# A change to a kernel

A Trainium2 kernel in raw Bass. Each change is traced through the code before it is run; then its result is given, and at the end why.

## The inputs

From the reference program:

~~~python
kernel_name = 'mk_cond_seq_d1_seqx_r4_0988b1'
~~~

The reference program's inputs, by name, type and shape:

~~~text
x: float32 [8, 512, 256]
itok_B_6_14: int32 [8]
L0_cond_ln_g: float32 [256]
L0_cond_ln_b: float32 [256]
L0_cond_subj_emb: float32 [32, 64]
L0_cond_hyp_w1: float32 [64, 128]
L0_cond_hyp_b1: float32 [128]
L0_cond_hyp_w2: float32 [128, 128]
L0_cond_hyp_b2: float32 [128]
L0_cond_sty_w1: float32 [128, 64]
L0_cond_sty_b1: float32 [64]
L0_cond_sty_w2: float32 [64, 512]
L0_cond_sty_b2: float32 [512]
L0_cond_router_w: float32 [256, 8]
L0_cond_exp_w1: float32 [8, 256, 1024]
L0_cond_exp_b1: float32 [8, 1024]
L0_cond_exp_w2: float32 [8, 1024, 256]
L0_cond_exp_b2: float32 [8, 256]
~~~

## The kernel

This version passes the check below. Parts that the changes do not touch are left out, as marked.

~~~python
from contextlib import ExitStack
import concourse.bass as bass
from concourse import mybir
F32 = mybir.dt.float32
F16 = mybir.dt.float16
I32 = mybir.dt.int32
ALU = mybir.AluOpType
ACT = mybir.ActivationFunctionType
AX_X = mybir.AxisListType.X
P = 128
B, T, D = 8, 512, 256
E, FF = 8, 1024
NSUBJ, SE, SH = 32, 64, 128
N = B * T
KD = D // P
FC = FF // P
JB = T // P
NJ = N // P
NBLK = E * NJ
NH = NBLK // P
TILES = (2 * N + E * (P - 1)) // P
ROWS = N + P + 8
HROW = D + E
WSCALE = 64.0
LN_EPS, T_EPS = 1e-5, 1e-8
UNIT = 2 * FF
UNITS = 2 * E
NSTAGE = 4
VEC_ROWS = 75
V_LNG, V_LNB, V_HB1, V_HB2, V_SB1, V_SB2 = 64, 66, 68, 69, 70, 71
C_ID, C_SLOT, C_NEGT, C_SLOTCOL, C_Q, C_DJ, C_DESC, C_TOK2, C_T128 = 0, 128, 256, 328, 400, 401, 405, 413, 415
C_END = C_T128 + 72
def moe_kernel(nc, x, ids, ln_g, ln_b, subj_emb, hyp_w1, hyp_b1, hyp_w2, hyp_b2, sty_w1, sty_b1,
               sty_w2, sty_b2, router_w, exp_w1, exp_b1, exp_w2, exp_b2, consts, consts16, out):
    h_dram = nc.dram_tensor("h_rows", (ROWS, HROW), F32).ap()
    x_v = x.rearrange("b (p j) d -> b p (j d)", j=JB)
    out_v = out[0:N, :].rearrange("(b p j) d -> b p (j d)", b=B, j=JB)
    h_v = h_dram[0:N, 0:D].rearrange("(b p j) d -> b p j d", b=B, j=JB)
    comb_v = h_dram[0:N, D:HROW].rearrange("(b p j) e -> b p j e", b=B, j=JB)
    w1_v = exp_w1.rearrange("e (k p) f -> e p k f", p=P)
    w2_v = exp_w2.rearrange("e (c p) d -> e p c d", p=P)
    def w_v(u):
        return (w2_v if u % 2 else w1_v)[u // 2]
    with ExitStack() as ctx:
        def sb(name, shape, dt=F32):
            return ctx.enter_context(nc.sbuf_tensor(name, shape, dt))
        def sem(name):
            return ctx.enter_context(nc.semaphore(name))
        whi = sb("whi", [P, UNITS * UNIT], F16)
        wlo = sb("wlo", [P, UNITS * UNIT], F16)
        stage = sb("stage", [P, NSTAGE, UNIT])
        cst = sb("cst", [P, C_END])
        c16 = sb("c16", [P, 2 * P], F16)
        xs = sb("xs", [P, 2, JB * D])
        xn = sb("xn", [P, 2, JB * D])
        hT = sb("hT", [P, 2, KD * T])
# ... lines 57 to 65 left out
        hTlo = xn[:, 0, D:2 * D].bitcast(F16).rearrange("p (a d) -> p a d", a=2)
        step16 = xn[:, 1, 0:2 * P].bitcast(F16).rearrange("p (a h s) -> p a h s", a=2, h=NH)
        junk = xn[:, 1, 2 * P:3 * P]
        hw1 = hrow[0:SE, 1, 0:SH]
        hw2 = hrow[:, 1, SH:2 * SH]
        sw1 = hrow[:, 1, 2 * SH:2 * SH + SH // 2]
        sw2 = hrow[0:SH // 2, 1, 320:320 + 2 * D]
        d1, d2, ex, oh1 = (hT[:, 1, i * NBLK:(i + 1) * NBLK] for i in range(4))
        tm = xn[:, 1, 3 * P:5 * P]
        csum, dstart = xn[:, 0, 2 * D:3 * D], xn[:, 0, 3 * D:4 * D]
        ones = xs[:, 0, 3 * D:4 * D]
        ge = xs[:, 1, 0:72 * E]
        vrows = sb("vrows", [P, P])
        vcol = sb("vcol", [P, VEC_ROWS])
        rw = sb("rw", [P, KD * E])
        idcol = sb("idcol", [B, 1], I32)
        se = sb("se", [B, SE])
# ... lines 83 to 92 left out
        lg = sb("lg", [P, NJ * E])
        selh = sb("selh", [P, NBLK + 1], F16)
        dsel = sb("dsel", [P, NBLK], F16)
        m8 = sb("m8", [P, 8, NJ])
# ... lines 97 to 111 left out
        banks = [ctx.enter_context(nc.psum_tensor(f"bank{i}", [P, 512], F32)) for i in range(8)]
# ... lines 113 to 122 left out
        slotrow = cst[:, C_SLOT:C_SLOT + P]
        desc = cst[:, C_DESC:C_DESC + E]
        qcol = cst[:, C_Q:C_Q + 1]
        upto = c16[:, 0:P]
        ones16 = c16[:, P:2 * P]
        s_cst, s_ids, s_se = sem("constants_loaded"), sem("ids_loaded"), sem("subjects_gathered")
        s_par = sem("parameters_loaded")
        s_x = [sem(f"x_loaded{i}") for i in range(2)]
        s_w = [sem(f"weights_staged{i}") for i in range(NSTAGE)]
        s_b2 = sem("b2_loaded")
        s_init = sem("out_initialised")
        s_zero = sem("zeros_ready")
        s_spare = sem("spare_rows_written")
        s_vz = sem("vector_rows_cleared")
        s_small_pe, s_small_v, s_small_a = sem("style_products"), sem("style_vector_steps"), sem("style_scalar_steps")
        s_lnv, s_sd = sem("token_stats"), sem("token_deviation")
        s_nrm = sem("token_norm_ready")
# ... lines 140 to 144 left out
        s_hrow, s_hst = sem("h_rows_copied"), [sem(f"h_rows_stored{i}") for i in range(2)]
        s_lgc = sem("logits_copied")
        s_v = sem("vector_chain")
        s_d, s_exp = sem("logits_less_max"), sem("router_exp")
        s_sel, s_cnt, s_ds, s_dp = sem("selection_ready"), sem("counts_done"), sem("selection_steps_ready"), sem("prefix_done")
        s_comb, s_combst = sem("combine_ready"), sem("combine_stored")
        s_whi, s_wlo = sem("w_hi_ready"), [sem(f"w_lo_ready{i}") for i in range(NSTAGE)]
        s_et = sem("tile_experts_ready")
        s_step, s_tab, s_tok = sem("slot_steps_ready"), sem("slot_table_done"), sem("slot_tokens_ready")
        s_gh = [sem(f"rows_gathered{i}") for i in range(2)]
        s_gt, s_hi, s_lo = sem("tile_transposed"), sem("tile_hi_ready"), sem("tile_lo_ready")
        s_hm, s_relu, s_split = sem("hidden_products"), sem("hidden_relu"), sem("hidden_split")
        s_ym, s_ys, s_yo = sem("y_products"), sem("y_biased"), sem("y_gated")
        s_gate, s_idx, s_sc = sem("gates_ready"), sem("scatter_index_ready"), sem("y_scattered")
        s_held = [sem("gather_waits_carried"), sem("scatter_waits_carried"), sem("modulation_waits_carried")]
        s_dv, s_fin = sem("vector_tile_chain"), sem("finished")
        def experts(engine, t):
            return nc.values_load_multi_w_load_instructions(
                etile[0:1, bass.ds(t, 6)], engines=[engine.engine], min_val=0, max_val=E - 1,
                skip_runtime_bounds_check_because="counts of 1 to E started experts, less 1")[1]
        whi_bytes, wlo_bytes = (w[:, :].bitcast(mybir.dt.uint8) for w in (whi, wlo))
        def weights(w_bytes, e, at, n):
            return w_bytes[:, bass.ds(e * (4 * UNIT) + 2 * at, 2 * n)].bitcast(F16)
        block = ctx.enter_context(nc.Block())
        @block.sync
        def _(sp_):
            sp_.dma_start(idcol[:, :], ids.rearrange("(b a) -> b a", a=1)).then_inc(s_ids, 16)
            sp_.dma_start(cst[:, :], consts).then_inc(s_cst, 16)
            sp_.dma_start(c16[:, :], consts16).then_inc(s_cst, 16)
            sp_.wait_ge(s_vz, 1)
            sp_.dma_start(vrows[0:64, :], exp_b1.rearrange("e (c p) -> (e c) p", p=P)).then_inc(s_par, 16)
            for at, v in ((V_LNG, ln_g), (V_LNB, ln_b), (V_HB1, hyp_b1), (V_HB2, hyp_b2), (V_SB2, sty_b2)):
                sp_.dma_start(vrows[at:at + v.shape[0] // P, :], v.rearrange("(r p) -> r p", p=P)).then_inc(s_par, 16)
            sp_.dma_start(vrows[V_SB1:V_SB1 + 1, 0:SH // 2], sty_b1.rearrange("(r p) -> r p", r=1)).then_inc(s_par, 16)
            sp_.dma_start(hw1[:, :], hyp_w1).then_inc(s_par, 16)
            sp_.dma_start(hw2[:, :], hyp_w2).then_inc(s_par, 16)
            sp_.dma_start(sw1[:, :], sty_w1).then_inc(s_par, 16)
            sp_.dma_start(sw2[:, :], sty_w2).then_inc(s_par, 16)
            sp_.dma_start(rw[:, :].rearrange("p (k e) -> p k e", k=KD), router_w.rearrange("(k p) e -> p k e", p=P)).then_inc(s_par, 16)
            def load_weights(g, slot):
                if not (isinstance(g, int) and g == 0):
                    sp_.wait_ge(s_wlo[slot], g)
                src = w_v(NSTAGE * g + slot)
                sp_.dma_start(stage[:, slot, :].rearrange("p (a n) -> p a n", a=src.shape[1]), src).then_inc(s_w[slot], 16)
            for slot in range(NSTAGE):
                load_weights(0, slot)
            load_weights(1, 0)
            load_weights(1, 1)
            def store_h(b, par):
                sp_.wait_ge(s_hrow, b + 1)
                sp_.dma_start(h_v[bass.ds(b, 1)].rearrange("b p j d -> (b p) j d"),
                              hrow[:, par, :].rearrange("p (j d) -> p j d", j=JB)).then_inc(s_hst[par], 16)
            with sp_.Fori(1, B // 2 - 1) as g:
                load_weights(g, 2)
                load_weights(g, 3)
                store_h(g * 2 - 2, 0)
                load_weights(g + 1, 0)
                load_weights(g + 1, 1)
                store_h(g * 2 - 1, 1)
            load_weights(B // 2 - 1, 2)
            load_weights(B // 2 - 1, 3)
            for b in range(B - 4, B):
                store_h(b, b % 2)
            sp_.wait_ge(s_comb, 1)
            for b in range(B):
                sp_.dma_start(comb_v[b], oh1[:, b * JB * E:(b + 1) * JB * E].rearrange("p (j e) -> p j e", e=E)).then_inc(s_combst, 16)
            for par in range(2):
                sp_.wait_ge(s_hst[par], 16 * (B // 2))
            sp_.dma_start(b2row[:, :], exp_b2.rearrange("e d -> (e d)").partition_broadcast(P)).then_inc(s_b2, 16)
        @block.gpsimd
        def _(gp):
            for b in range(2):
                gp.dma_start(xs[:, b, :], x_v[b]).then_inc(s_x[b], 16)
            gp.memset(vrows[:, :], 0.0).then_inc(s_vz, 1)
            gp.memset(zero[:, :], 0.0).then_inc(s_zero, 1)
            gp.wait_ge(s_ids, 16)
            gp.indirect_dma_start(out=se[:, :], out_offset=None, in_=subj_emb,
                                  in_offset=bass.IndirectOffsetOnAxis(ap=idcol[:, 0:1], axis=0)).then_inc(s_se, 16)
            gp.wait_ge(s_zero, 1)
            gp.dma_start(h_dram[N:N + P, :], zero[:, :]).then_inc(s_spare, 16)
# ... lines 225 to 227 left out
            def carry(t, kind):
                if not (isinstance(t, int) and t == 0):
                    gp.wait_ge(s_held[kind], t)
                gp.tensor_tensor(held_gp[:, kind:kind + 1], zero[0:1, 0:1], zero[0:1, 0:1], ALU.add).then_inc(s_held[kind], 1)
            def start_out(b, par):
                if isinstance(b, int):
                    gp.wait_ge(s_x[par], b // 2 * 16 + 16)
                else:
                    gp.wait_ge(s_x[par], (b - par) * 8 + 16)
                gp.dma_start(out_v[bass.ds(b, 1)].rearrange("b p n -> (b p) n"), xs[:, par, :]).then_inc(s_init, 16)
            def load_x(b, par):
                gp.wait_ge(s_xn, b - 1)
                gp.wait_ge(s_init, b * 16 - 16)
                gp.dma_start(xs[:, par, :], x_v[bass.ds(b, 1)].rearrange("b p n -> (b p) n")).then_inc(s_x[par], 16)
            def modulate(b, par):
                gp.wait_ge(s_mc, b + 1)
                carry(b, 2)
                for k in range(KD):
                    ins = gp.tensor_scalar(hT[:, par, k * T:(k + 1) * T], hT[:, par, k * T:(k + 1) * T],
                                           tnv[:, par, 3, k:k + 1], tnv[:, par, 5, k:k + 1], ALU.mult, ALU.add)
                ins.then_inc(s_h2, 1)
# ... lines 249 to 256 left out
                    load_x(b + 2, par)
            for b in range(B - 2, B):
                modulate(b - 2, b % 2)
                start_out(b, b % 2)
            modulate(B - 2, 0)
            modulate(B - 1, 1)
            def gather(t, par):
                gp.wait_ge(s_tok, t + 1)
                if not (isinstance(t, int) and t < 2):
                    gp.wait_ge(s_gate, t - 1)
                carry(t, 0)
                gp.indirect_dma_start(out=hg[:, par, :], out_offset=None, in_=h_dram,
                                      in_offset=bass.IndirectOffsetOnAxis(ap=idxg[par][:, 0:1], axis=0)).then_inc(s_gh[par], 16)
            def scatter(t, par):
                if not (isinstance(t, int) and t == 0):
                    gp.wait_ge(s_sc, t * 16)
                gp.tensor_copy(idxs[par][:, :], tok[:, bass.ds(t, 1)]).then_inc(s_idx, 1)
                gp.wait_ge(s_idx, t + 1)
                gp.wait_ge(s_yo, t + 1)
                carry(t, 1)
                gp.indirect_dma_start(out=out, out_offset=bass.IndirectOffsetOnAxis(ap=idxs[par][:, 0:1], axis=0),
                                      in_=yout[:, par, :], in_offset=None, compute_op=ALU.add).then_inc(s_sc, 16)
            gp.wait_ge(s_hst[0], 16 * (B // 2))
            gp.wait_ge(s_hst[1], 16 * (B // 2))
            gp.wait_ge(s_spare, 16 * 4)
            gp.wait_ge(s_combst, 16 * B)
            gp.wait_ge(s_init, 16 * B)
            for t in range(5):
                gather(t, t % 2)
            for t in range(2, 4):
                scatter(t - 2, t % 2)
                gather(t + 3, 1 - t % 2)
            with gp.Fori(4, TILES - 5, 2) as i:
# ... lines 290 to 298 left out
        def _(act):
            def style_softplus():
                act.wait_ge(s_small_v, 10)
                nc.scalar.activation(sp[:, 2, :], sp[:, 1, :], ACT.Exp).then_inc(s_small_a, 1)
                act.wait_ge(s_small_v, 11)
                nc.scalar.activation(sp[:, 4, :], sp[:, 3, :], ACT.Ln).then_inc(s_small_a, 1)
            def deviation(b, par):
                act.wait_ge(s_lnv, b + 1)
                nc.scalar.activation(lnv[:, par, 1, :], lnv[:, par, 0, :], ACT.Sqrt).then_inc(s_sd, 1)
            def normalise(b, par):
                act.wait_ge(s_nrm, b + 1)
                if not (isinstance(b, int) and b < 2):
                    act.wait_ge(s_tr, b - 1)
                for j in range(JB):
                    ins = nc.scalar.activation(xn[:, par, j * D:(j + 1) * D], xs[:, par, j * D:(j + 1) * D], ACT.Identity,
                                               bias=lnv[:, par, 3, j:j + 1], scale=lnv[:, par, 2, j:j + 1])
                ins.then_inc(s_xn, 1)
            def affine(b, par):
                act.wait_ge(s_tr, b + 1)
                if not (isinstance(b, int) and b < 2):
                    act.wait_ge(s_log, b - 1)
                for k in range(KD):
                    ins = nc.scalar.activation(hT[:, par, k * T:(k + 1) * T], bk_T[k][:, :], ACT.Identity,
                                               bias=vcol[:, V_LNB + k:V_LNB + k + 1], scale=vcol[:, V_LNG + k:V_LNG + k + 1])
                ins.then_inc(s_hT, 1)
            def time_deviation(b, par):
                act.wait_ge(s_tst, b + 1)
                nc.scalar.activation(tnv[:, par, 1, :], tnv[:, par, 0, :], ACT.Sqrt).then_inc(s_tsd, 1)
            def rows(b, par):
                act.wait_ge(s_back, b + 1)
                if not (isinstance(b, int) and b < 2):
                    act.wait_ge(s_hst[par], (b - par) * 8)
                for g in range(2):
                    ins = nc.scalar.activation(hrow[:, par, g * 512:(g + 1) * 512], bk_back[g][:, :], ACT.Copy)
                ins.then_inc(s_hrow, 1)
            def w_hi(g, slot):
                act.wait_ge(s_w[slot], 16 * g + 16)
                nc.scalar.activation(whi[:, bass.ds(g * (NSTAGE * UNIT) + slot * UNIT, UNIT)], stage[:, slot, :],
                                     ACT.Copy, scale=WSCALE).then_inc(s_whi, 1)
            deviation(0, 0)
            normalise(0, 0)
            deviation(1, 1)
            act.wait_ge(s_small_v, 1)
            affine(0, 0)
            normalise(1, 1)
            style_softplus()
            for slot in range(NSTAGE):
                w_hi(0, slot)
            with act.Fori(1, B // 2) as g:
                for par in range(2):
                    b = g * 2 + par
                    time_deviation(b - 2, par)
                    affine(b - 1, 1 - par)
                    deviation(b, par)
                    w_hi(g, 2 * par)
                    normalise(b, par)
                    w_hi(g, 2 * par + 1)
                    rows(b - 2, par)
            time_deviation(B - 2, 0)
            affine(B - 1, 1)
            time_deviation(B - 1, 1)
            rows(B - 2, 0)
            rows(B - 1, 1)
            act.wait_ge(s_d, 1)
            nc.scalar.activation(ex[:, :], d1[:, :], ACT.Exp).then_inc(s_exp, 1)
            def relu(t, half, b1_t):
                act.wait_ge(s_hm, 2 * t + half + 1)
                for c in range(4 * half, 4 * half + 4):
                    ins = nc.scalar.activation(hid32[:, c * P:(c + 1) * P], bk_hid[half][:, (c - 4 * half) * P:(c - 4 * half + 1) * P],
                                               ACT.Relu, bias=vcol[:, bass.ds(b1_t * FC + c, 1)], scale=1.0 / WSCALE)
                ins.then_inc(s_relu, 1)
            def tile_hi(t, par):
                act.wait_ge(s_gt, t + 1)
                nc.scalar.activation(hThi[:, par, :], bk_g[:, 0:D], ACT.Copy).then_inc(s_hi, 1)
            def gate_y(t, par):
                act.wait_ge(s_ys, t + 1)
                if not (isinstance(t, int) and t < 2):
                    act.wait_ge(s_sc, t * 16 - 16)
                nc.scalar.activation(yout[:, par, :], ysum[:, par, :], ACT.Copy, scale=gates[:, bass.ds(t, 1)]).then_inc(s_yo, 1)
            act.wait_ge(s_et, 1)
            def step(t, par, e):
                relu(t, 0, e)
                if not (isinstance(t, int) and t + 1 == TILES):
                    tile_hi(t + 1, 1 - par)
                if not (isinstance(t, int) and t < 2):
                    gate_y(t - 2, par)
                relu(t, 1, e)
# ... lines 386 to 394 left out
            for t in range(TILES - 3, TILES):
                step(t, t % 2, es[t - TILES + 5])
            for t in range(TILES, TILES + 2):
                gate_y(t - 2, t % 2)
        @block.tensor
        def _(pe):
            pe.wait_ge(s_cst, 32)
            def transposes(b, par):
                pe.wait_ge(s_xn, b + 1)
                if not (isinstance(b, int) and b == 0):
                    pe.wait_ge(s_hT, b)
                for k in range(KD):
                    for j in range(JB):
                        ins = nc.tensor.transpose(bk_T[k][:, j * P:(j + 1) * P], xn[:, par, j * D + k * P:j * D + (k + 1) * P], ident)
                ins.then_inc(s_tr, 1)
            def back(b, par):
                pe.wait_ge(s_h2, b + 1)
                if not (isinstance(b, int) and b == 0):
                    pe.wait_ge(s_hrow, b)
                for j in range(JB):
                    for k in range(KD):
                        at = (j % 2) * D + k * P
                        ins = nc.tensor.transpose(bk_back[j // 2][:, at:at + P], hT[:, par, k * T + j * P:k * T + (j + 1) * P], ident)
                ins.then_inc(s_back, 1)
                if not (isinstance(b, int) and b < 2):
                    pe.wait_ge(s_lgc, b - 1)
                for j in range(JB):
                    for k in range(KD):
                        ins = nc.tensor.matmul(bk_log[par][:, j * E:(j + 1) * E], hT[:, par, k * T + j * P:k * T + (j + 1) * P],
                                               rw[:, k * E:(k + 1) * E], start=(k == 0), stop=(k == KD - 1))
                ins.then_inc(s_log, 1)
            transposes(0, 0)
            pe.wait_ge(s_par, 16 * 12)
            nc.tensor.transpose(bk_small[:, 0:VEC_ROWS], vrows[0:VEC_ROWS, :], ident[0:VEC_ROWS, 0:VEC_ROWS]).then_inc(s_small_pe, 1)
            pe.wait_ge(s_se, 16)
            nc.tensor.transpose(bk_cnt[0:SE, 0:B], se[:, :], ident[0:B, 0:B]).then_inc(s_small_pe, 1)
            pe.wait_ge(s_small_v, 2)
            nc.tensor.matmul(bk_small[:, 0:B], hw1[:, :], sT[0:SE, 0, :], start=True, stop=True).then_inc(s_small_pe, 1)
            pe.wait_ge(s_small_v, 3)
            nc.tensor.matmul(bk_cnt[:, 0:B], hw2[:, :], sT[:, 1, :], start=True, stop=True).then_inc(s_small_pe, 1)
            pe.wait_ge(s_small_v, 4)
            nc.tensor.matmul(bk_small[0:SH // 2, 0:B], sw1[:, :], sT[:, 2, :], start=True, stop=True).then_inc(s_small_pe, 1)
            pe.wait_ge(s_small_v, 5)
            for c in range(4):
                ins = nc.tensor.matmul(bk_cnt[:, c * B:(c + 1) * B], sw2[:, c * P:(c + 1) * P], sT[0:SH // 2, 3, :], start=True, stop=True)
# ... lines 440 to 446 left out
                back(i - 1, 0)
                transposes(i + 1, 0)
                back(i, 1)
            transposes(B - 1, 1)
            back(B - 2, 0)
            back(B - 1, 1)
            pe.wait_ge(s_sel, 1)
            nc.tensor.matmul(bk_cnt[:, 0:NBLK], ones16, selh[:, 1:NBLK + 1], start=True, stop=True).then_inc(s_cnt, 1)
            pe.wait_ge(s_ds, 1)
            for h in range(NH):
                ins = nc.tensor.matmul(bk_small[:, h * P:(h + 1) * P], dsel[:, h * P:(h + 1) * P], upto, start=True, stop=True)
            ins.then_inc(s_dp, 1)
            def slot_table(t, par):
                if isinstance(t, int) and t < 3:
                    pe.wait_ge(s_step, t + 1)
                    if t > 0:
                        pe.wait_ge(s_tok, t)
                for h in range(NH):
                    ins = nc.tensor.matmul(bk_tab[:, 0:P + 2], step16[:, par, h, :], table[:, h, :], start=(h == 0), stop=(h == NH - 1))
                ins.then_inc(s_tab, 1)
            def tile_transpose(t, par):
                if isinstance(t, int):
                    pe.wait_ge(s_gh[par], 16 * (t // 2 + 1))
                else:
                    pe.wait_ge(s_gh[par], (t - par) * 8 + 16)
                for k in range(KD):
                    ins = nc.tensor.transpose(bk_g[:, k * P:(k + 1) * P], hg[:, par, k * P:(k + 1) * P], ident)
                ins.then_inc(s_gt, 1)
            def products(half, t, par, e, ty, par_y, e_y):
                yhalf = 1 - half
                if t is not None and half == 0:
                    pe.wait_ge(s_lo, t + 1)
                if t is None or not (isinstance(t, int) and t == 0):
                    pe.wait_ge(s_split, 2 * t + half - 1 if t is not None else 2 * ty + yhalf + 1)
                for i in range(4):
                    if t is not None:
# ... lines 483 to 503 left out
                    y_ins.then_inc(s_ym, 1)
            for t in range(3):
                slot_table(t, t % 2)
            pe.wait_ge(s_et, 1)
            pe.wait_ge(s_whi, UNITS)
            for slot in range(NSTAGE):
                pe.wait_ge(s_wlo[slot], len(range(slot, UNITS, NSTAGE)))
            def step(t, par, es):
                def tile(u):
                    return None if isinstance(u, int) and not 0 <= u < TILES else u
                products(0, tile(t), par, es[2], tile(t - 2), par, es[0])
                if tile(t + 1) is not None:
                    tile_transpose(t + 1, 1 - par)
                if tile(t + 3) is not None:
                    slot_table(t + 3, 1 - par)
                products(1, tile(t), par, es[2], tile(t - 1), 1 - par, es[1])
# ... lines 520 to 532 left out
        def _(ve):
            links = [0]
            def link(ins):
                links[0] += 1
                ins.then_inc(s_v, 1)
                ve.wait_ge(s_v, links[0])
            V = nc.vector
# ... lines 540 to 559 left out
            def token_norm(b, par, at):
                ve.wait_ge(s_sd, b + 1)
                V.reciprocal(lnv[:, par, 2, :], lnv[:, par, 1, :]).then_inc(s_vb, 1)
                ve.wait_ge(s_vb, at + 1)
                V.scalar_tensor_tensor(out=lnv[:, par, 3, :], in0=mv[:, par, :, 0], scalar=-1.0, in1=lnv[:, par, 2, :],
                                       op0=ALU.mult, op1=ALU.mult).then_inc(s_nrm, 1)
            def time_stats(b, par, at):
                ve.wait_ge(s_hT, b + 1)
                for k in range(KD):
                    ins = V.bn_stats(tns[:, k, :], hT[:, par, k * T:(k + 1) * T])
                ins.then_inc(s_vb, 1)
                ve.wait_ge(s_vb, at + 1)
                ve.memset(held_ve[:, :], 0.0)
                for k in range(KD):
                    ins = V.bn_aggr(tmv[:, par, k, :], tns[:, k, :])
                ins.then_inc(s_vb, 1)
                ve.wait_ge(s_vb, at + 2)
                V.tensor_scalar(tnv[:, par, 0, :], tmv[:, par, :, 1], T_EPS, None, ALU.add).then_inc(s_tst, 1)
            def modulation(b, par, at):
                ve.wait_ge(s_tsd, b + 1)
                V.reciprocal(tnv[:, par, 2, :], tnv[:, par, 1, :]).then_inc(s_vb, 1)
                ve.wait_ge(s_vb, at + 1)
                g_b = gam_v[:, bass.ds(b, 1), :].rearrange("p b k -> p (b k)")
                e_b = bet_v[:, bass.ds(b, 1), :].rearrange("p b k -> p (b k)")
                V.tensor_tensor(tnv[:, par, 3, :], tnv[:, par, 2, :], g_b, ALU.mult).then_inc(s_vb, 1)
                ve.wait_ge(s_vb, at + 2)
                V.tensor_tensor(tnv[:, par, 4, :], tmv[:, par, :, 0], tnv[:, par, 3, :], ALU.mult).then_inc(s_vb, 1)
                ve.wait_ge(s_vb, at + 3)
                V.tensor_tensor(tnv[:, par, 5, :], e_b, tnv[:, par, 4, :], ALU.subtract).then_inc(s_mc, 1)
            def copy_logits(b, par):
                ve.wait_ge(s_log, b + 1)
                V.tensor_copy(lg[:, bass.ds(b * JB * E, JB * E)], bk_log[par][:, 0:JB * E]).then_inc(s_lgc, 1)
            L = 8
            token_stats(0, 0, 0)
# ... lines 594 to 601 left out
            ve.wait_ge(s_small_pe, 3)
            V.tensor_scalar(sT[:, 1, :], bk_small[:, 0:B], vcol[:, V_HB1:V_HB1 + 1], 0.0, ALU.add, ALU.max).then_inc(s_small_v, 1)
            ve.wait_ge(s_small_pe, 4)
            V.tensor_scalar(sT[:, 2, :], bk_cnt[:, 0:B], vcol[:, V_HB2:V_HB2 + 1], None, ALU.add).then_inc(s_small_v, 1)
            ve.wait_ge(s_small_pe, 5)
            V.tensor_scalar(sT[0:SH // 2, 3, :], bk_small[0:SH // 2, 0:B], vcol[0:SH // 2, V_SB1:V_SB1 + 1], 0.0, ALU.add, ALU.max).then_inc(s_small_v, 1)
            ve.wait_ge(s_small_pe, 6)
            for c in range(4):
# ... lines 610 to 627 left out
            link(V.tensor_scalar(gam[:, :], sp[:, 5, :], T_EPS, None, ALU.add))
            def w_lo(g, slot):
                at = g * (NSTAGE * UNIT) + slot * UNIT
                ve.wait_ge(s_whi, g * NSTAGE + slot + 1)
                V.scalar_tensor_tensor(out=wlo[:, bass.ds(at, UNIT)], in0=stage[:, slot, :], scalar=WSCALE,
                                       in1=whi[:, bass.ds(at, UNIT)], op0=ALU.mult, op1=ALU.subtract).then_inc(s_wlo[slot], 1)
            w_lo(0, 0)
            w_lo(0, 1)
            with ve.Fori(1, B // 2) as g:
                for par in range(2):
# ... lines 638 to 644 left out
                    time_stats(b - 1, 1 - par, at + 6)
                    w_lo(g - 1 + par, first + 1)
                    copy_logits(b - 2, par)
            at = (B - 2) * L + 8
            modulation(B - 2, 0, at)
            time_stats(B - 1, 1, at + 3)
            modulation(B - 1, 1, at + 5)
            w_lo(B // 2 - 1, 2)
            copy_logits(B - 2, 0)
            w_lo(B // 2 - 1, 3)
            copy_logits(B - 1, 1)
            vb_end = at + 8
            def by_expert(a):
                return a.rearrange("p (j e) -> p j e", e=E)
            def over(a):
                return a.unsqueeze(2).broadcast_to([P, NJ, E])
            desc_b = desc.unsqueeze(1).broadcast_to([P, NJ, E])
            lg3, d13, d23, ex3, oh13, tm3 = (by_expert(a[:, :]) for a in (lg, d1, d2, ex, oh1, tm))
            ve.wait_ge(s_lgc, B)
            ve.wait_ge(s_init, 16 * B)
            link(V.memset(ones[:, :], 1.0))
            link(V.tensor_reduce(m8[:, 0, :], lg3, AX_X, ALU.max))
            V.tensor_tensor(d13, lg3, over(m8[:, 0, :]), ALU.subtract).then_inc(s_d, 1)
            ve.wait_ge(s_d, 1)
            link(V.scalar_tensor_tensor(out=tm3, in0=d13, scalar=0.0, in1=desc_b, op0=ALU.is_ge, op1=ALU.mult))
            link(V.tensor_reduce(m8[:, 1, :], tm3, AX_X, ALU.max))
            link(V.tensor_tensor(oh13, desc_b, over(m8[:, 1, :]), ALU.is_equal))
            link(V.scalar_tensor_tensor(out=d2[:, :], in0=oh1[:, :], scalar=-3e38, in1=d1[:, :], op0=ALU.mult, op1=ALU.add))
            link(V.tensor_reduce(m8[:, 2, :], d23, AX_X, ALU.max))
            link(V.tensor_tensor(tm3, d23, over(m8[:, 2, :]), ALU.is_ge))
            link(V.tensor_tensor(d23, tm3, desc_b, ALU.mult))
            link(V.tensor_reduce(m8[:, 3, :], d23, AX_X, ALU.max))
            link(V.tensor_tensor(tm3, desc_b, over(m8[:, 3, :]), ALU.is_equal))
            link(V.tensor_tensor(d2[:, :], tm[:, :], oh1[:, :], ALU.add))
            V.tensor_copy(selh[:, 1:NBLK + 1].rearrange("p (e j) -> p j e", e=E), d23).then_inc(s_sel, 1)
            ve.wait_ge(s_sel, 1)
            V.tensor_tensor(dsel[:, :], selh[:, 1:NBLK + 1], selh[:, 0:NBLK], ALU.subtract).then_inc(s_ds, 1)
            ve.wait_ge(s_exp, 1)
            link(V.tensor_reduce(m8[:, 4, :], ex3, AX_X, ALU.add))
            link(V.reciprocal(m8[:, 5, :], m8[:, 4, :]))
            link(V.tensor_tensor(ex3, ex3, over(m8[:, 5, :]), ALU.mult))
            link(V.tensor_tensor(tm[:, :], ex[:, :], d2[:, :], ALU.mult))
            link(V.tensor_reduce(m8[:, 6, :], tm3, AX_X, ALU.add))
            link(V.reciprocal(m8[:, 7, :], m8[:, 6, :]))
            V.tensor_tensor(oh13, tm3, over(m8[:, 7, :]), ALU.mult).then_inc(s_comb, 1)
            ve.wait_ge(s_cnt, 1)
            cnt = bk_cnt[:, 0:NBLK]
            link(V.tensor_tensor_scan(csum[:, :], ones[:, :], cnt, 0.0, ALU.mult, ALU.add))
            link(V.tensor_reduce(ne[:, 0, :], cnt.rearrange("p (e j) -> p e j", e=E), AX_X, ALU.add))
            link(V.tensor_scalar(nei[:, 0, :], ne[:, 0, :], float(P - 1), None, ALU.add))
            link(V.tensor_single_scalar(nei[:, 1, :], nei[:, 0, :], -P, ALU.bitwise_and))
# ... lines 696 to 714 left out
            def slot_steps(t, par):
                for h in range(NH):
                    ins = V.tensor_scalar(step16[:, par, h, :], slotrow, stcol[:, h:h + 1], cst[:, bass.ds(t + C_NEGT, 1)],
                                          ALU.subtract, ALU.is_ge)
                ins.then_inc(s_step, 1)
            def tokens_compare(t, par):
                ve.wait_ge(s_tab, t + 1)
                V.tensor_scalar(junk, bk_tab[:, 0:P], cst[:, bass.ds(t + C_SLOTCOL, 1)], None, ALU.is_le).then_inc(s_dv, 1)
                V.tensor_tensor_reduce(rj[:, :], bk_tab[:, P:P + 2], cst[:, C_TOK2:C_TOK2 + 2], 1.0, 0.0,
                                       ALU.mult, ALU.add, rt[:, par, 1:2]).then_inc(s_dv, 1)
            def tokens_count(par, done):
                ve.wait_ge(s_dv, done)
                V.tensor_reduce(rt[:, par, 0:1], junk, AX_X, ALU.add).then_inc(s_dv, 1)
            def tokens_place(par, done):
                ve.wait_ge(s_dv, done)
                V.tensor_scalar(rt[:, par, 2:3], rt[:, par, 0:1], float(P), qcol, ALU.is_ge, ALU.mult)
                V.scalar_tensor_tensor(out=rt[:, par, 3:4], in0=rt[:, par, 0:1], scalar=float(JB), in1=rt[:, par, 1:2],
                                       op0=ALU.mult, op1=ALU.add).then_inc(s_dv, 1)
            def tokens_index(t, par, done):
                if isinstance(t, int) and t == 2:
                    ve.wait_ge(s_gh[par], 16)
                ve.wait_ge(s_dv, done)
                V.tensor_tensor(idxg[par][:, :], rt[:, par, 2:3], rt[:, par, 3:4], ALU.add)
                V.tensor_tensor(tok[:, bass.ds(t, 1)], rt[:, par, 2:3], rt[:, par, 3:4], ALU.add).then_inc(s_tok, 1)
            def gate(t, par, e):
                V.tensor_copy(gates[:, bass.ds(t, 1)], hg[:, par, bass.ds(e + D, 1)]).then_inc(s_gate, 1)
            def tile_lo(t, par):
                ve.wait_ge(s_hi, t + 1)
                V.tensor_tensor(hTlo[:, par, :], bk_g[:, 0:D], hThi[:, par, :], ALU.subtract).then_inc(s_lo, 1)
            def split_hi(t, par, half):
                ve.wait_ge(s_relu, 2 * t + half + 1)
                a, b = half * 512, half * 512 + 512
                V.tensor_copy(hidhi[:, par, a:b], hid32[:, a:b]).then_inc(s_dv, 1)
            def split_lo(par, half, done):
                a, b = half * 512, half * 512 + 512
                ve.wait_ge(s_dv, done)
                V.tensor_tensor(hidlo[:, par, a:b], hid32[:, a:b], hidhi[:, par, a:b], ALU.subtract).then_inc(s_split, 1)
            def bias_y(t, par, e):
                ve.wait_ge(s_ym, 2 * t + 2)
                V.scalar_tensor_tensor(out=ysum[:, par, :], in0=bk_y[par][:, 0:D], scalar=1.0 / WSCALE,
                                       in1=b2row[:, bass.ds(e * D, D)], op0=ALU.mult, op1=ALU.add).then_inc(s_ys, 1)
            def tile_experts():
                t128 = cst[:, C_T128:C_T128 + 72].unsqueeze(2).broadcast_to([P, 72, E])
                ge3 = ge[:, :].rearrange("p (t e) -> p t e", e=E)
                link(V.tensor_tensor(ge3, t128, ne[:, 3, :].unsqueeze(1).broadcast_to([P, 72, E]), ALU.is_ge))
                link(V.tensor_reduce(tm[:, 0:72], ge3, AX_X, ALU.add))
                link(V.memset(etile[:, :], 0))
                V.tensor_scalar(etile[:, 2:74], tm[:, 0:72], -1.0, None, ALU.add).then_inc(s_et, 1)
            at = vb_end
            slot_steps(0, 0)
# ... lines 765 to 777 left out
            def step(t, par, at, e, e_y):
                def tile(u):
                    return not isinstance(u, int) or 0 <= u < TILES
                other, tokens = 1 - par, tile(t + 3)
                gate(t, par, e)
                if tile(t - 2):
                    bias_y(t - 2, par, e_y)
                if tile(t + 4):
                    slot_steps(t + 4, par)
                split_hi(t, par, 0)
                if tokens:
                    tokens_compare(t + 3, other)
                split_lo(par, 0, at + 1)
                if tile(t + 1):
                    tile_lo(t + 1, other)
                n = 1
                if tokens:
                    tokens_count(other, at + 3)
                    n = 4
                split_hi(t, par, 1)
                if tokens:
                    tokens_place(other, at + 4)
                split_lo(par, 1, at + n + 1)
                if tokens:
                    tokens_index(t + 3, other, at + 6)
                return 6 if tokens else 2
            base = at
            es = experts(ve, 0)
            LT = step(0, 0, base, es[2], None)
# ... lines 807 to 839 left out
    c16 = np.ones((P, 2 * P), np.float16)
    c16[:, 0:P] = q[:, None] <= q
    return c, c16
_INS = ["x", "itok_B_6_14"] + ["L0_cond_" + n for n in (
    "ln_g", "ln_b", "subj_emb", "hyp_w1", "hyp_b1", "hyp_w2", "hyp_b2", "sty_w1", "sty_b1", "sty_w2", "sty_b2",
    "router_w", "exp_w1", "exp_b1", "exp_w2", "exp_b2")]
def kernel(**inputs):
# ... lines 847 to 852 left out
    for name, a in named:
        arrays[f"in_{name}"] = a
        args.append(nc.dram_tensor(f"in_{name}", a.shape, mybir.dt.from_np(a.dtype), kind="ExternalInput").ap())
    args.append(nc.dram_tensor("out_rows", (ROWS, D), F32, kind="ExternalOutput").ap())
# ... lines 857 to 860 left out
~~~

## The check

Each version is built for the chip and then run in the instruction-level simulator with its race detector on. The run must end, and the outputs must be finite and agree with the reference within bounds. A version can fail by a data race, a semaphore race, a deadlock, NaN or inf, wrong values, a read of memory that it has not written, or a refusal by the build. The simulator fills memory that was never written with NaN and refuses most reads of bytes that still belong to an earlier tile.

## Change 1, to the kernel above

~~~diff
--- before.py
+++ after.py
@@ -70,10 +70,10 @@
         hw2 = hrow[:, 1, SH:2 * SH]
         sw1 = hrow[:, 1, 2 * SH:2 * SH + SH // 2]
         sw2 = hrow[0:SH // 2, 1, 320:320 + 2 * D]
-        d1, d2, ex, oh1 = (hT[:, 1, i * NBLK:(i + 1) * NBLK] for i in range(4))
+        d1, d2, ex, oh1 = (xs[:, 0, i * NBLK:(i + 1) * NBLK] for i in range(4))
         tm = xn[:, 1, 3 * P:5 * P]
         csum, dstart = xn[:, 0, 2 * D:3 * D], xn[:, 0, 3 * D:4 * D]
-        ones = xs[:, 0, 3 * D:4 * D]
+        ones = xn[:, 0, 0:NBLK]
         ge = xs[:, 1, 0:72 * E]
         vrows = sb("vrows", [P, P])
         vcol = sb("vcol", [P, VEC_ROWS])
@@ -126,7 +126,7 @@
         upto = c16[:, 0:P]
         ones16 = c16[:, P:2 * P]
         s_cst, s_ids, s_se = sem("constants_loaded"), sem("ids_loaded"), sem("subjects_gathered")
-        s_par = sem("parameters_loaded")
+        s_cst16, s_par = sem("constants16_loaded"), sem("parameters_loaded")
         s_x = [sem(f"x_loaded{i}") for i in range(2)]
         s_w = [sem(f"weights_staged{i}") for i in range(NSTAGE)]
         s_b2 = sem("b2_loaded")
@@ -149,6 +149,7 @@
         s_sel, s_cnt, s_ds, s_dp = sem("selection_ready"), sem("counts_done"), sem("selection_steps_ready"), sem("prefix_done")
         s_comb, s_combst = sem("combine_ready"), sem("combine_stored")
         s_whi, s_wlo = sem("w_hi_ready"), [sem(f"w_lo_ready{i}") for i in range(NSTAGE)]
+        s_wsc, s_wlast = sem("last_weights_scaled"), sem("last_w_lo_ready")
         s_et = sem("tile_experts_ready")
         s_step, s_tab, s_tok = sem("slot_steps_ready"), sem("slot_table_done"), sem("slot_tokens_ready")
         s_gh = [sem(f"rows_gathered{i}") for i in range(2)]
@@ -170,7 +171,6 @@
         def _(sp_):
             sp_.dma_start(idcol[:, :], ids.rearrange("(b a) -> b a", a=1)).then_inc(s_ids, 16)
             sp_.dma_start(cst[:, :], consts).then_inc(s_cst, 16)
-            sp_.dma_start(c16[:, :], consts16).then_inc(s_cst, 16)
             sp_.wait_ge(s_vz, 1)
             sp_.dma_start(vrows[0:64, :], exp_b1.rearrange("e (c p) -> (e c) p", p=P)).then_inc(s_par, 16)
             for at, v in ((V_LNG, ln_g), (V_LNB, ln_b), (V_HB1, hyp_b1), (V_HB2, hyp_b2), (V_SB2, sty_b2)):
@@ -181,6 +181,7 @@
             sp_.dma_start(sw1[:, :], sty_w1).then_inc(s_par, 16)
             sp_.dma_start(sw2[:, :], sty_w2).then_inc(s_par, 16)
             sp_.dma_start(rw[:, :].rearrange("p (k e) -> p k e", k=KD), router_w.rearrange("(k p) e -> p k e", p=P)).then_inc(s_par, 16)
+            sp_.dma_start(c16[:, :], consts16).then_inc(s_cst16, 16)
             def load_weights(g, slot):
                 if not (isinstance(g, int) and g == 0):
                     sp_.wait_ge(s_wlo[slot], g)
@@ -205,17 +206,18 @@
             load_weights(B // 2 - 1, 3)
             for b in range(B - 4, B):
                 store_h(b, b % 2)
-            sp_.wait_ge(s_comb, 1)
-            for b in range(B):
-                sp_.dma_start(comb_v[b], oh1[:, b * JB * E:(b + 1) * JB * E].rearrange("p (j e) -> p j e", e=E)).then_inc(s_combst, 16)
+            for part, batches in enumerate((range(0, B - 2), range(B - 2, B))):
+                sp_.wait_ge(s_comb, part + 1)
+                for b in batches:
+                    sp_.dma_start(comb_v[b], oh1[:, b * JB * E:(b + 1) * JB * E].rearrange("p (j e) -> p j e", e=E)).then_inc(s_combst, 16)
             for par in range(2):
                 sp_.wait_ge(s_hst[par], 16 * (B // 2))
             sp_.dma_start(b2row[:, :], exp_b2.rearrange("e d -> (e d)").partition_broadcast(P)).then_inc(s_b2, 16)
         @block.gpsimd
         def _(gp):
+            gp.memset(vrows[:, :], 0.0).then_inc(s_vz, 1)
             for b in range(2):
                 gp.dma_start(xs[:, b, :], x_v[b]).then_inc(s_x[b], 16)
-            gp.memset(vrows[:, :], 0.0).then_inc(s_vz, 1)
             gp.memset(zero[:, :], 0.0).then_inc(s_zero, 1)
             gp.wait_ge(s_ids, 16)
             gp.indirect_dma_start(out=se[:, :], out_offset=None, in_=subj_emb,
@@ -260,6 +262,10 @@
                 start_out(b, b % 2)
             modulate(B - 2, 0)
             modulate(B - 1, 1)
+            for i, u in enumerate((UNITS - 2, UNITS - 1)):
+                gp.wait_ge(s_wsc, i + 1)
+                gp.tensor_tensor(wlo[:, u * UNIT:(u + 1) * UNIT], stage[:, u % NSTAGE, :], whi[:, u * UNIT:(u + 1) * UNIT],
+                                 ALU.subtract).then_inc(s_wlast, 1)
             def gather(t, par):
                 gp.wait_ge(s_tok, t + 1)
                 if not (isinstance(t, int) and t < 2):
@@ -342,25 +348,34 @@
             affine(0, 0)
             normalise(1, 1)
             style_softplus()
-            for slot in range(NSTAGE):
-                w_hi(0, slot)
+            w_hi(0, 0)
+            w_hi(0, 1)
             with act.Fori(1, B // 2) as g:
                 for par in range(2):
                     b = g * 2 + par
                     time_deviation(b - 2, par)
                     affine(b - 1, 1 - par)
+                    w_hi(g - 1 + par, 2 - 2 * par)
                     deviation(b, par)
-                    w_hi(g, 2 * par)
                     normalise(b, par)
-                    w_hi(g, 2 * par + 1)
+                    w_hi(g - 1 + par, 3 - 2 * par)
                     rows(b - 2, par)
             time_deviation(B - 2, 0)
             affine(B - 1, 1)
             time_deviation(B - 1, 1)
             rows(B - 2, 0)
+            def router_exp(part, a, b):
+                act.wait_ge(s_d, part + 1)
+                nc.scalar.activation(ex[:, a:b], d1[:, a:b], ACT.Exp).then_inc(s_exp, 1)
+            def last_weights(u):
+                w_hi(u // NSTAGE, u % NSTAGE)
+                at = stage[:, u % NSTAGE, :]
+                nc.scalar.activation(at, at, ACT.Copy, scale=WSCALE).then_inc(s_wsc, 1)
+            router_exp(0, 0, (B - 2) * JB * E)
+            last_weights(UNITS - 2)
             rows(B - 1, 1)
-            act.wait_ge(s_d, 1)
-            nc.scalar.activation(ex[:, :], d1[:, :], ACT.Exp).then_inc(s_exp, 1)
+            router_exp(1, (B - 2) * JB * E, NJ * E)
+            last_weights(UNITS - 1)
             def relu(t, half, b1_t):
                 act.wait_ge(s_hm, 2 * t + half + 1)
                 for c in range(4 * half, 4 * half + 4):
@@ -398,7 +413,7 @@
                 gate_y(t - 2, t % 2)
         @block.tensor
         def _(pe):
-            pe.wait_ge(s_cst, 32)
+            pe.wait_ge(s_cst, 16)
             def transposes(b, par):
                 pe.wait_ge(s_xn, b + 1)
                 if not (isinstance(b, int) and b == 0):
@@ -450,7 +465,8 @@
             transposes(B - 1, 1)
             back(B - 2, 0)
             back(B - 1, 1)
-            pe.wait_ge(s_sel, 1)
+            pe.wait_ge(s_cst16, 16)
+            pe.wait_ge(s_sel, 2)
             nc.tensor.matmul(bk_cnt[:, 0:NBLK], ones16, selh[:, 1:NBLK + 1], start=True, stop=True).then_inc(s_cnt, 1)
             pe.wait_ge(s_ds, 1)
             for h in range(NH):
@@ -507,7 +523,8 @@
             pe.wait_ge(s_et, 1)
             pe.wait_ge(s_whi, UNITS)
             for slot in range(NSTAGE):
-                pe.wait_ge(s_wlo[slot], len(range(slot, UNITS, NSTAGE)))
+                pe.wait_ge(s_wlo[slot], len(range(slot, UNITS - 2, NSTAGE)))
+            pe.wait_ge(s_wlast, 2)
             def step(t, par, es):
                 def tile(u):
                     return None if isinstance(u, int) and not 0 <= u < TILES else u
@@ -649,44 +666,49 @@
             modulation(B - 2, 0, at)
             time_stats(B - 1, 1, at + 3)
             modulation(B - 1, 1, at + 5)
-            w_lo(B // 2 - 1, 2)
+            vb_end = at + 8
+            link(V.memset(ones[:, :], 1.0))
+            def select(part, j0, j1):
+                n = j1 - j0
+                cols = slice(j0 * E, j1 * E)
+                def over(i):
+                    return m8[:, i, j0:j1].unsqueeze(2).broadcast_to([P, n, E])
+                desc_b = desc.unsqueeze(1).broadcast_to([P, n, E])
+                lg_, d1_, d2_, ex_, oh1_, tm_ = (a[:, cols] for a in (lg, d1, d2, ex, oh1, tm))
+                lg3, d13, d23, ex3, oh13, tm3 = (a.rearrange("p (j e) -> p j e", e=E) for a in (lg_, d1_, d2_, ex_, oh1_, tm_))
+                link(V.tensor_reduce(m8[:, 0, j0:j1], lg3, AX_X, ALU.max))
+                V.tensor_tensor(d13, lg3, over(0), ALU.subtract).then_inc(s_d, 1)
+                ve.wait_ge(s_d, part + 1)
+                link(V.scalar_tensor_tensor(out=tm3, in0=d13, scalar=0.0, in1=desc_b, op0=ALU.is_ge, op1=ALU.mult))
+                link(V.tensor_reduce(m8[:, 1, j0:j1], tm3, AX_X, ALU.max))
+                link(V.tensor_tensor(oh13, desc_b, over(1), ALU.is_equal))
+                link(V.scalar_tensor_tensor(out=d2_, in0=oh1_, scalar=-3e38, in1=d1_, op0=ALU.mult, op1=ALU.add))
+                link(V.tensor_reduce(m8[:, 2, j0:j1], d23, AX_X, ALU.max))
+                link(V.tensor_tensor(tm3, d23, over(2), ALU.is_ge))
+                link(V.tensor_tensor(d23, tm3, desc_b, ALU.mult))
+                link(V.tensor_reduce(m8[:, 3, j0:j1], d23, AX_X, ALU.max))
+                link(V.tensor_tensor(tm3, desc_b, over(3), ALU.is_equal))
+                link(V.tensor_tensor(d2_, tm_, oh1_, ALU.add))
+                V.tensor_copy(selh[:, 1:NBLK + 1].rearrange("p (e j) -> p j e", e=E)[:, j0:j1, :], d23).then_inc(s_sel, 1)
+                if j1 == NJ:
+                    ve.wait_ge(s_sel, 2)
+                    V.tensor_tensor(dsel[:, :], selh[:, 1:NBLK + 1], selh[:, 0:NBLK], ALU.subtract).then_inc(s_ds, 1)
+                ve.wait_ge(s_exp, part + 1)
+                link(V.tensor_reduce(m8[:, 4, j0:j1], ex3, AX_X, ALU.add))
+                link(V.reciprocal(m8[:, 5, j0:j1], m8[:, 4, j0:j1]))
+                link(V.tensor_tensor(ex3, ex3, over(5), ALU.mult))
+                link(V.tensor_tensor(tm_, ex_, d2_, ALU.mult))
+                link(V.tensor_reduce(m8[:, 6, j0:j1], tm3, AX_X, ALU.add))
+                link(V.reciprocal(m8[:, 7, j0:j1], m8[:, 6, j0:j1]))
+                V.tensor_tensor(oh13, tm3, over(7), ALU.mult).then_inc(s_comb, 1)
+            ve.wait_ge(s_init, 16 * (B - 1))
+            ve.wait_ge(s_lgc, B - 2)
+            select(0, 0, (B - 2) * JB)
             copy_logits(B - 2, 0)
-            w_lo(B // 2 - 1, 3)
             copy_logits(B - 1, 1)
-            vb_end = at + 8
-            def by_expert(a):
-                return a.rearrange("p (j e) -> p j e", e=E)
-            def over(a):
-                return a.unsqueeze(2).broadcast_to([P, NJ, E])
-            desc_b = desc.unsqueeze(1).broadcast_to([P, NJ, E])
-            lg3, d13, d23, ex3, oh13, tm3 = (by_expert(a[:, :]) for a in (lg, d1, d2, ex, oh1, tm))
             ve.wait_ge(s_lgc, B)
             ve.wait_ge(s_init, 16 * B)
-            link(V.memset(ones[:, :], 1.0))
-            link(V.tensor_reduce(m8[:, 0, :], lg3, AX_X, ALU.max))
-            V.tensor_tensor(d13, lg3, over(m8[:, 0, :]), ALU.subtract).then_inc(s_d, 1)
-            ve.wait_ge(s_d, 1)
-            link(V.scalar_tensor_tensor(out=tm3, in0=d13, scalar=0.0, in1=desc_b, op0=ALU.is_ge, op1=ALU.mult))
-            link(V.tensor_reduce(m8[:, 1, :], tm3, AX_X, ALU.max))
-            link(V.tensor_tensor(oh13, desc_b, over(m8[:, 1, :]), ALU.is_equal))
-            link(V.scalar_tensor_tensor(out=d2[:, :], in0=oh1[:, :], scalar=-3e38, in1=d1[:, :], op0=ALU.mult, op1=ALU.add))
-            link(V.tensor_reduce(m8[:, 2, :], d23, AX_X, ALU.max))
-            link(V.tensor_tensor(tm3, d23, over(m8[:, 2, :]), ALU.is_ge))
-            link(V.tensor_tensor(d23, tm3, desc_b, ALU.mult))
-            link(V.tensor_reduce(m8[:, 3, :], d23, AX_X, ALU.max))
-            link(V.tensor_tensor(tm3, desc_b, over(m8[:, 3, :]), ALU.is_equal))
-            link(V.tensor_tensor(d2[:, :], tm[:, :], oh1[:, :], ALU.add))
-            V.tensor_copy(selh[:, 1:NBLK + 1].rearrange("p (e j) -> p j e", e=E), d23).then_inc(s_sel, 1)
-            ve.wait_ge(s_sel, 1)
-            V.tensor_tensor(dsel[:, :], selh[:, 1:NBLK + 1], selh[:, 0:NBLK], ALU.subtract).then_inc(s_ds, 1)
-            ve.wait_ge(s_exp, 1)
-            link(V.tensor_reduce(m8[:, 4, :], ex3, AX_X, ALU.add))
-            link(V.reciprocal(m8[:, 5, :], m8[:, 4, :]))
-            link(V.tensor_tensor(ex3, ex3, over(m8[:, 5, :]), ALU.mult))
-            link(V.tensor_tensor(tm[:, :], ex[:, :], d2[:, :], ALU.mult))
-            link(V.tensor_reduce(m8[:, 6, :], tm3, AX_X, ALU.add))
-            link(V.reciprocal(m8[:, 7, :], m8[:, 6, :]))
-            V.tensor_tensor(oh13, tm3, over(m8[:, 7, :]), ALU.mult).then_inc(s_comb, 1)
+            select(1, (B - 2) * JB, NJ)
             ve.wait_ge(s_cnt, 1)
             cnt = bk_cnt[:, 0:NBLK]
             link(V.tensor_tensor_scan(csum[:, :], ones[:, :], cnt, 0.0, ALU.mult, ALU.add))
~~~

### Trace

1. The hunks in order.
 a. `d1, d2, ex, oh1` move from `hT[:, 1]` to `xs[:, 0]`. `ones` moves to `xn[:, 0, 0:NBLK]`.
 b. The `c16` load gets its own semaphore `s_cst16` and is issued later. PE waits `s_cst` 16, then `s_cst16` 16.
 c. New semaphores `s_wsc` and `s_wlast`.
 d. The `comb_v` stores are split in two parts on `s_comb` 1 and 2.
 e. The `vrows` memset goes ahead of the first `xs` loads.
 f. GpSimd computes the last two `wlo` units.
 g. ScalarE's `w_hi` order shifts; `router_exp` and `last_weights` are added.
 h. PE waits `s_sel` 2, fewer `s_wlo`, and `s_wlast` 2.
 i. VectorE's router becomes `select`, called twice; the first call comes after `ve.wait_ge(s_init, 16 * (B - 1))`.

2. Sizes. NJ = 4096/128 = 32 and NBLK = 8*32 = 256, so four views take columns 0 to 1023 of `xs[:, 0]`, whose width is JB*D = 1024. `ones` takes `xn[:, 0, 0:256]`; `hTlo` starts at 256, `csum` at 512, `dstart` at 768. The shapes fit, with no overlap among the printed views. Lines 57 to 65 are left out and not guessed at.

3. Is `ones` written while PE still reads `xn[:, 0]`? The memset follows `time_stats(B - 1, 1, ...)`, which waits `s_hT` 8. `affine(7)` waits `s_tr` 8 before that increment, so all token transposes have finished. The same chain covers `tm` in `xn[:, 1, 384:640]`. Closed by `act.wait_ge(s_tr, b + 1)`.

4. Constants. `s_cst` now receives 16 in all, from `cst`, and PE waits for 16. `ones16` and `upto` are read only after `pe.wait_ge(s_cst16, 16)`. `s_par` still counts 1+5+1+4+1 = 12 DMAs. The moved memset still gives `s_vz` before SP loads `vrows`. A wait for `s_cst` on a left-out line cannot be checked.

5. Weight order. ScalarE now issues (0,0), (0,1); at g=1, par 0 gives (0,2), (0,3) and par 1 gives (1,0), (1,1); at g=3 the pairs are (2,2), (2,3), (3,0), (3,1); then units 14 and 15. `s_whi` still climbs in unit order, so `g * NSTAGE + slot + 1` matches. Can it deadlock? `w_hi(2, 2)` at g=3 needs `load_weights(2, 2)`, which needs `s_wlo[2]` 2, given by VectorE in its g=2 trip. `w_hi(3, 0)` needs the load in SP's g=2 trip, behind `store_h(2)`, whose `rows(2)` runs in ScalarE's g=2 trip. No cycle appears in the printed lines.

6. Units 14 and 15. `last_weights` writes whi, then scales `stage` in place, then raises `s_wsc`. ScalarE is strict FIFO, and no later load refills slots 2 and 3. GpSimd waits `s_wsc` 1 and 2, and its operands are all in SBUF. Slots 2 and 3 then have three `s_wlo` increments each, and `len(range(2, 14, 4))` is 3; slots 0 and 1 give 4. `s_wlast` reaches 2. Counts agree.

7. Cross-engine order at the tail. ScalarE waits at `router_exp(0)` before `rows(7)`. `s_d` 1 needs `s_lgc` 6, hence `back(5)`, and `s_init`. None of these needs `rows(7)`: `back(7)` needs `s_hrow` 7, from `rows(6)`, issued earlier. GpSimd's modulations need `s_mc`, raised before `select`. No hang there.

8. `select` internals. Part 0 covers j 0 to 23, part 1 covers 24 to 31. Every m8, d1, d2, ex, oh1 and tm column set is disjoint by part. `dsel` and PE both wait for `s_sel` 2. The first `comb_v` stores read oh1 columns 0 to 191 after `s_comb` 1, and part 1 writes only 192 to 255.

9. Now the reuse of `xs[:, 0]`. Its earlier readers are the VectorE statistics, `normalise(6)`, and the DMA of `start_out(6, 0)`, which reads `xs[:, 0, :]`. The first two are ordered by VectorE's own `s_vb` waits and by the `s_hT` chain of step 3. For the DMA only `ve.wait_ge(s_init, 16 * (B - 1))` stands, a wait for 112. Does 112 mean that DMAs 0 to 6 have landed?

10. The increments: each `start_out` adds 16 to the single `s_init`, eight DMAs, 128 in all. GpSimd's tail is `modulate(4)`, `start_out(6)`, `modulate(5)`, `start_out(7)`. Before `start_out(7)` come `s_mc` 6, `s_held` 5 and `s_x[1]` 64; none waits for DMA 6. So both can be in flight from a base of at most 96. Sixteen further increments can come as 16 from DMA 6, or 8 and 8, or 16 from DMA 7 alone. The Trainium skill's DMA page states that a DMA's 16 increments come from engines finishing independently, and that with two DMAs in flight on one semaphore a wait for the earlier total can pass before the earlier one has landed.

11. Could something else hold DMA 7 back, or prove DMA 6 complete? VectorE has by then waited `s_tsd` 8, `s_hT` 8 and, next, `s_lgc` 6. `s_lgc` 6 proves `modulate(5)` done, the instruction just ahead of `start_out(7)`, so it leaves DMA 7 free to run. `load_x` stops at batch 7, whose wait is `s_init` 7*16-16 = 96, DMAs 0 to 5. Nothing waits for DMA 6 alone. No line closes it.

12. Contrast with the older waits: `load_x(b)` waits 16*(b-1), which orders DMAs up to b-2; its exact place in the loop is left out. `s_x`, `s_hst`, `s_gh` and `s_w` are split per slot, and `s_spare`, `s_combst`, `s_par` are awaited at full totals. The replaced code awaited `s_init` at 16*B, a total that only all eight can reach. The second call, `select(1)`, does the same and is sound.

13. Consequence: the wait can be met by different increments, a semaphore race. Behind it, `select(0)` writes d1 into `xs[:, 0, 0:192]` while DMA 6 may still be reading x rows for `out`. The ambiguous wait is met first; the data race is its effect. If completion on GpSimd's queue were taken as ordered, the wait would be sound, but the skill's page denies that order. No other place shows a fault, so the forecast is a semaphore race on `s_init` at 112.

Verdict before the run: it fails with a semaphore race (chance of passing: 17 in 100).

### Result

The version failed with a semaphore race.

~~~text
SemaphoreRace: DVE (I-4063) waits for semaphore $112 out_initialised >= 112, which can be met by Pool (I-268) (incremented it to 112) and also by Pool (I-275) (incremented it to 128): on hardware the wait may pass after either.
~~~

## Trying a fix

Steps 9 to 11 found it: DVE I-4063 is `ve.wait_ge(s_init, 16 * (B - 1))`; Pool I-268, reaching 112, is `start_out(6, 0)`, and I-275, reaching 128, is `start_out(7, 1)`. The latter's increments must be ordered behind the first seven DMAs' increments.

~~~diff
--- before.py
+++ after.py
@@ -260,4 +260,6 @@
             for b in range(B - 2, B):
                 modulate(b - 2, b % 2)
+                if b == B - 1:
+                    gp.wait_ge(s_init, 16 * b)
                 start_out(b, b % 2)
             modulate(B - 2, 0)
~~~

GpSimd issues `start_out(7, 1)` only after `s_init` reaches 112, which DMAs 0 to 6 alone can supply, so both waits for 112 are unambiguous and `xs[:, 0]` is free. The new wait needs only DMAs already issued, hence no deadlock; the total stays 128. A data race in the tail that the first fault hid, or an alias in a left-out line, remains possible. Chance of passing: 86 in 100.

The patched version passed the check.

The run confirms that holding back `start_out(7, 1)` settles the race and that no fault was hidden behind it in the simulator; the patched version was not run on a chip. The "must" before the patch is too strong: increments of `start_out(7, 1)` ordered behind VectorE's wait for 112 would be safe as well, and a separate semaphore for that DMA, with `select(1)` waiting for both, would also remove the ambiguity. The patch cures the fault but adds more order than needed: it gives up the overlap of the last two `out` DMAs, and GpSimd's `modulate(B - 2, 0)` and `modulate(B - 1, 1)` now also queue behind the wait. The rest of the change stays.

## Why change 1 failed

The Trainium skill's DMA page gives the rule: engines finish independently, so with two DMAs in flight on one semaphore the lower total can be reached before the earlier DMA has landed. An increment that a wait did not count is safe once it is ordered after the wait or after those that the wait counted, and the patch supplies the second order.

The earlier kernel waited there for `16 * B`, which only all eight DMAs together reach.

On hardware batch 6's rows of `out` could come out wrong: `select(0)` writes `d1` into `xs[:, 0, 0:192]` while batch 6's DMA may still read `xs[:, 0, :]` for `out`. Not run.

The trace in hindsight. The forecast was right. Steps 9 to 11 decided it. Step 10's base of "at most 96" recounts as six DMAs of 16, and step 11's `load_x` wait at batch 7 as 7*16-16 = 96. Steps 3, 6 and 8 (the reuse of `xn`, the last weight units, the `select` parts) are settled for the checker by the patched version, which leaves those lines alone. Steps 5 and 7 rested on printed lines only, with parts of the loops left out; the pass settles their deadlock doubts for the simulator too. Step 12 left open where `load_x` stands in its loop, because those lines are left out.

To carry over. Where a wait counts only part of a DMA semaphore's total, check that the increments of every later DMA on that semaphore are ordered after the wait or after all the increments that it counts; if neither holds, the count does not identify which DMA finished.
